# A change to a kernel

A Trainium2 kernel in raw Bass. Each change is traced through the code before it is run; then its result is given, and at the end why.

## The inputs

From the reference program:

~~~python
kernel_name = 'mk_perceiver_d4_seqx_r4_0a58b2'
~~~

The reference program's inputs, by name, type and shape:

~~~text
x: float32 [1, 128, 256]
ctx_768: float32 [1, 12544, 192]
mask_BxS2_bf1: bool [1, 12544]
L0_xattn_Wq: float32 [256, 256]
L0_xattn_Wk: float32 [192, 256]
L0_xattn_Wv: float32 [192, 256]
L0_xattn_Wo: float32 [256, 256]
L0_attn_W_qkv: float32 [768, 256]
L0_attn_b_qkv: float32 [768]
L0_attn_W_out: float32 [256, 256]
L0_attn_b_out: float32 [256]
L0_attn_W_gate: float32 [256, 256]
L0_attn_b_gate: float32 [256]
L0_attn_scale_gain: float32 [11, 16]
L0_attn_W_qscale: float32 [11, 16]
L0_attn_identity_bypass: float32 [16]
L0_ffn_gate_w: float32 [8, 256]
L0_ffn_w_gate: float32 [8, 1024, 256]
L0_ffn_w_up: float32 [8, 1024, 256]
L0_ffn_w_down: float32 [8, 256, 1024]
L1_xattn_Wq: float32 [256, 256]
L1_xattn_bq: float32 [256]
L1_xattn_Wk: float32 [192, 256]
L1_xattn_bk: float32 [256]
L1_xattn_Wv: float32 [192, 256]
L1_xattn_bv: float32 [256]
L1_xattn_Wo: float32 [256, 256]
L1_xattn_bo: float32 [256]
L1_attn_w_qkv: float32 [256, 768]
L1_attn_wo: float32 [256, 256]
L1_attn_lambda_q1: float32 [16]
L1_attn_lambda_q2: float32 [16]
L1_attn_lambda_k1: float32 [16]
L1_attn_lambda_k2: float32 [16]
L1_attn_norm_w: float32 [16, 16]
L1_ffn_router_w: float32 [8, 256]
L1_ffn_w1: float32 [8, 1024, 256]
L1_ffn_b1: float32 [8, 1024]
L1_ffn_w2: float32 [8, 256, 1024]
L1_ffn_b2: float32 [8, 256]
L2_xattn_Wq: float32 [256, 256]
L2_xattn_bq: float32 [256]
L2_xattn_Wk: float32 [192, 256]
L2_xattn_bk: float32 [256]
L2_xattn_Wv: float32 [192, 256]
L2_xattn_bv: float32 [256]
L2_xattn_Wo: float32 [256, 256]
L2_xattn_bo: float32 [256]
L2_attn_wq: float32 [256, 256]
L2_attn_wk: float32 [256, 256]
L2_attn_wv: float32 [256, 256]
L2_attn_wo: float32 [256, 256]
L2_ffn_Ws: float32 [256, 8]
L2_ffn_bs: float32 [8]
L2_ffn_W1: float32 [8, 256, 1024]
L2_ffn_b1: float32 [8, 1024]
L2_ffn_W2: float32 [8, 1024, 256]
L2_ffn_b2: float32 [8, 256]
L3_xattn_Wq: float32 [256, 1024]
L3_xattn_Wk: float32 [192, 1024]
L3_xattn_Wv: float32 [192, 1024]
L3_xattn_Wo: float32 [1024, 256]
L3_xattn_bo: float32 [256]
L3_xattn_q_down: float32 [256, 32]
L3_xattn_q_up: float32 [32, 1024]
L3_xattn_q_alpha: float32 [1]
L3_xattn_k_down: float32 [192, 32]
L3_xattn_k_up: float32 [32, 1024]
L3_xattn_k_alpha: float32 [1]
L3_xattn_v_down: float32 [192, 32]
L3_xattn_v_up: float32 [32, 1024]
L3_xattn_v_alpha: float32 [1]
L3_xattn_o_down: float32 [1024, 32]
L3_xattn_o_up: float32 [32, 256]
L3_xattn_o_alpha: float32 [1]
L3_xattn_Wk_ipa: float32 [192, 1024]
L3_xattn_Wv_ipa: float32 [192, 1024]
L3_attn_w_q: float32 [16, 64, 256]
L3_attn_w_k: float32 [16, 64, 256]
L3_attn_w_v: float32 [16, 64, 256]
L3_attn_w_o: float32 [1024, 256]
L3_ffn_Wg: float32 [256, 8]
L3_ffn_W1: float32 [8, 256, 1024]
L3_ffn_b1: float32 [8, 1024]
L3_ffn_W2: float32 [8, 1024, 256]
L3_ffn_b2: float32 [8, 256]
L3_ffn_Ws1: float32 [256, 1024]
L3_ffn_bs1: float32 [1024]
L3_ffn_Ws2: float32 [1024, 256]
L3_ffn_bs2: float32 [256]
~~~

## The kernel

This version passes the check below. Parts that the changes do not touch are left out, as marked.

~~~python
from contextlib import ExitStack
import numpy as np
import concourse.bass as bass
from concourse import mybir
F32 = mybir.dt.float32
BF16 = mybir.dt.bfloat16
F32R = mybir.dt.float32r
U8 = mybir.dt.uint8
U32 = mybir.dt.uint32
I32 = mybir.dt.int32
ALU = mybir.AluOpType
ACT = mybir.ActivationFunctionType
AX = mybir.AxisListType
T = 128
D = 256
DG = D // 128
H = 16
HD = D // H
C = 192
C1 = C - 128
NK = 12544
CH = 1792
NCH = NK // CH
TPC = CH // 128
SUB = CH // 4
GT = TPC // 2
GW = GT * 128
VW = HD + 1
SEG = 6 * HD
# ... lines 30 to 32 left out
class Stage:
    def __init__(self, nc, ctx, tag):
        self.nc, self.ctx, self.tag, self.sems = nc, ctx, tag, {}
    def sem(self, name):
        if name not in self.sems:
            self.sems[name] = self.nc.alloc_semaphore(f"{self.tag}_{name}")
        return self.sems[name]
    def sb(self, name, shape, dt=F32):
        return self.ctx.enter_context(self.nc.sbuf_tensor(f"{self.tag}_{name}", shape, dt))
# ... lines 42 to 46 left out
    def clear(self):
        self.nc.clear_and_free_semaphores(list(self.sems.values()))
# ... lines 49 to 51 left out
def at_least(eng, sem, value):
    if isinstance(value, int) and value <= 0:
        return
    eng.wait_ge(sem, value)
def chain(eng, sem):
    count = [0]
    def link(ins):
        count[0] += 1
        ins.then_inc(sem, 1)
        eng.wait_ge(sem, count[0])
    return link
def dram(ap, offset, pattern):
    return bass.AP(ap.tensor, offset, pattern)
def bank(g, n, lo=0, hi=BANK):
    return g.ps[:, n * BANK + lo:n * BANK + hi]
def row_view(ap, offset, n, parts=128):
    return dram(ap, offset, [[0, parts], [1, n]])
def norm_vector(dve, g, st, link):
# ... lines 70 to 76 left out
    dve.tensor_copy(g.xnT[:].rearrange("p k t -> p (k t)"), bank(g, 7, 0, D)).then_inc(st.sem("xnT"), 1)
# ... lines 78 to 83 left out
        last = pe.transpose(bank(g, 7, k * 128, k * 128 + 128), g.xn[:, k * 128:k * 128 + 128], g.ident)
# ... lines 85 to 87 left out
        st = Stage(nc, ctx, "setup")
# ... lines 89 to 117 left out
def project_context(nc, g, a):
    NL = 3
    W = CH // 2
    NH = 2 * NCH
    NK2 = NL * DG
    ND = NL * D
    RING = PARTS_RING
    with ExitStack() as ctx:
        st = Stage(nc, ctx, "proj")
        sem, written = st.sem, g.drain.sem
# ... lines 128 to 135 left out
        w_a, w_b = st.sb("w_a", [128, 2, ND]), st.sb("w_b", [128, 2, ND])
        wh_a, wl_a = st.sb("wh_a", [128, 2, ND], F32R), st.sb("wl_a", [128, 2, ND], F32R)
        wh_b, wl_b = st.sb("wh_b", [128, 2, ND], F32R), st.sb("wl_b", [128, 2, ND], F32R)
# ... lines 139 to 145 stand in the diff
        wq = spare[:, 0:DG * D].rearrange("p (k n) -> p k n", k=DG)
        q, qrest = spare[:, DG * D:DG * D + D], spare[:, DG * D + D:DG * D + 2 * D]
        qparts = spare[:, DG * D + 2 * D:DG * D + 2 * D + 3 * D // 2].bitcast(BF16).rearrange("p (i n) -> p i n", i=3)
        late = [("value", i, t) for i in (NH - 2, NH - 1) for t in range(GT)]
        LAST = []
        for i in (NH - 2, NH - 1):
            for n in range(NK2):
# ... lines 153 to 159 stand in the diff
            at = (4 + n % 2 * 2) * BANK
            return g.ps[:, at:at + 2 * BANK].rearrange("p (s c) -> p s c", s=2)[:, :, 0:ND // 2]
        block = st.block()
        @block.sync
        def _(sp):
            def load(i):
                keys = slice(i * W, i * W + W)
                if i >= 2:
                    sp.wait_ge(sem("split"), 2 * (i - 1))
                sp.dma_start(raw_a[i % 2][:], a["ctxT"][0:128, keys]).then_inc(sem(f"ctx{i % 2}"), 16)
                for copy in range(2):
                    sp.dma_start(raw_b[i % 2][copy * C1:copy * C1 + C1, :], a["ctxT"][128:C, keys])\
                      .then_inc(sem(f"ctx{i % 2}"), 16)
            def load_weights(l, w, name, landed):
                cols = slice(l * D, l * D + D)
                sp.dma_start(w_a[:, w, cols], a[f"L{l}_xattn_{name}"][0:128, :]).then_inc(landed, 16)
                for copy in range(2):
                    sp.dma_start(w_b[copy * C1:copy * C1 + C1, w, cols], a[f"L{l}_xattn_{name}"][128:C, :])\
                      .then_inc(landed, 16)
            def store_parts(u):
                i, n = u // NK2, u % NK2
                l, k = n // DG, n % DG
                sp.wait_ge(sem("low"), u + 1)
                dst = dram(g.key_parts, ((l * 3) * D + k * 128) * NK + i * W, [[NK, 128], [D * NK, 3], [1, W]])
                sp.dma_start(dst, parts[u % RING][:]).then_inc(written(f"parts_out{u % RING}"), 16)
# ... lines 185 to 187 left out
            sp.dma_start(wq, a["L0_xattn_Wq"].rearrange("(k p) n -> p k n", p=128)).then_inc(sem("wq"), 16)
# ... lines 189 to 196 left out
            sp.dma_start(dram(g.mask_row, 0, [[NK // 128, 128], [1, NK // 128]]), drop_bf[:])\
              .then_inc(written("mask_out"), 16)
# ... lines 199 to 206 left out
        def _(pe):
            def key_tile(i, n):
                u = i * NK2 + n
                at_least(pe, sem("rest"), u - 1)
                out, p, cols = key_bank(u), i % 2, slice(n * 128, n * 128 + 128)
                for j, (w, x) in enumerate(((wh_a, high_a), (wh_a, low_a), (wl_a, high_a), (wh_b, both_b), (wl_b, both_b))):
# ... lines 213 to 216 left out
            def value_tile(i, t):
                u = i * GT + t
                at_least(pe, sem("values"), u - 1)
                out, p, keys = value_bank(u), i % 2, slice(t * 128, t * 128 + 128)
                for j, (x, w) in enumerate(((high_a, wh_a), (high_a, wl_a), (low_a, wh_a), (both_b, wh_b), (both_b, wl_b))):
                    for s in range(2):
                        last = pe.matmul(out[:, s, :], x[p][:, keys], w[:, 1, s * (ND // 2):(s + 1) * (ND // 2)],
                                         start=(j == 0), stop=(j == 4))
                last.then_inc(sem("value_in_psum"), 1)
            norm_tensor(pe, g, st)
            pe.wait_ge(sem("some"), 1)
# ... lines 228 to 243 stand in the diff
            for t in range(GT):
                value_tile(0, t)
            pe.wait_ge(sem("value_in_psum"), GT)
            for i in range(1, NH - 2):
# ... lines 248 to 253 left out
            pe.wait_ge(sem("split"), 2 * NH)
# ... lines 255 to 257 left out
        def _(act):
            def high(u):
                l, k = u % NK2 // DG, u % DG
                act.wait_ge(sem("key_in_psum"), u + 1)
                at_least(act, written(f"parts_out{u % RING}"), 16 * (u // RING))
                act.activation(parts[u % RING][:, 0, :].rearrange("p (s c) -> p s c", s=2), key_bank(u), ACT.Identity,
                               bias=bk[:, l, k:k + 1]).then_inc(sem("high"), 1)
            def middle(u):
                act.wait_ge(sem("rest"), u + 1)
                act.copy(parts[u % RING][:, 1, :], rest[u % 2][:]).then_inc(sem("middle"), 1)
            def round_context(i):
                act.wait_ge(sem(f"ctx{i % 2}"), 48 * (i // 2 + 1))
                at_least(act, sem("key_in_psum"), NK2 * (i - 1))
                at_least(act, sem("value_in_psum"), GT * (i - 1))
                act.activation(high_a[i % 2][:], raw_a[i % 2][:], ACT.Identity, accum_out=sums[:, 0, i:i + 1])\
                   .then_inc(sem("rounded"), 1)
                act.activation(both_b[i % 2][:], raw_b[i % 2][:], ACT.Identity, accum_out=sums[:, 1, i:i + 1])\
                   .then_inc(sem("rounded"), 1)
            def round_key_weights(l):
                cols = slice(l * D, l * D + D)
                act.wait_ge(sem(f"key_weights{l}"), KEY_LOADS[l])
                act.copy(wh_a[:, 0, cols], w_a[:, 0, cols]).then_inc(sem("key_weights_rounded"), 1)
                act.copy(wh_b[:, 0, cols], w_b[:, 0, cols]).then_inc(sem("key_weights_rounded"), 1)
            def round_value_weights():
                act.wait_ge(sem("value_weights"), 16 * 3 * NL)
                act.copy(wh_a[:, 1, :], w_a[:, 1, :]).then_inc(sem("value_weights_rounded"), 1)
                act.copy(wh_b[:, 1, :], w_b[:, 1, :]).then_inc(sem("value_weights_rounded"), 1)
            def store_values(c, l):
                act.wait_ge(sem("values"), TPC * (c + 1))
# ... lines 287 to 314 stand in the diff
                    u = i * NK2 + n
                    high(u)
                    middle(u - 1)
                    c, l = divmod(STORES.index((i, n)), NL) if (i, n) in STORES else (0, NL)
                    if l < NL:
                        store_values(c, l)
                if i + 2 < NH:
                    round_context(i + 2)
            middle(NH * NK2 - 1)
        @block.vector
        def _(dve):
            link = chain(dve, sem("dve_step"))
            dve.memset(bk[:, 0, :], 0.0).then_inc(sem("bk_zero"), 1)
            dve.memset(values[0][:, :, :, HD:VW], 1.0).then_inc(sem("ones"), 1)
            norm_vector(dve, g, st, link)
            def low_context(i):
                p = i % 2
                dve.wait_ge(sem("rounded"), 2 * i + 2)
                dve.tensor_tensor(low_a[p][:], raw_a[p][:], high_a[p][:], ALU.subtract).then_inc(sem("split"), 1)
                dve.tensor_tensor(both_b[p][C1:, :], raw_b[p][C1:, :], both_b[p][C1:, :], ALU.subtract)\
# ... lines 335 to 337 left out
            dve.tensor_reduce(some[:], maskf[:], AX.X, ALU.add).then_inc(sem("some"), 1)
            dve.wait_ge(sem("mask_count"), 1)
            dve.tensor_scalar(g.any_key[:], bank(g, 6, 0, 1), 0.5, None, ALU.is_gt).then_inc(sem("any_key"), 1)
# ... lines 341 to 366 stand in the diff
                dve.tensor_tensor(qparts[:, 2, :], qrest, qparts[:, 1, :], ALU.subtract).then_inc(sem("qparts"), 1)
            def key_rest(i, n):
                u = i * NK2 + n
                l, k = n // DG, n % DG
                dve.wait_ge(sem("high"), u + 1)
                at_least(dve, sem("low"), u - 1)
                dve.scalar_tensor_tensor(out=rest[u % 2][:].rearrange("p (s c) -> p s c", s=2), in0=key_bank(u),
                                         scalar=bk[:, l, k:k + 1],
                                         in1=parts[u % RING][:, 0, :].rearrange("p (s c) -> p s c", s=2),
                                         op0=ALU.add, op1=ALU.subtract).then_inc(sem("rest"), 1)
# ... lines 377 to 400 stand in the diff
            dve.wait_ge(written("query_out"), 16)
            dve.memset(values[1][:, :, :, HD:VW], 1.0).then_inc(sem("ones"), 1)
            dve.wait_ge(sem("ones"), 2)
            for i in range(1, NH - 2):
# ... lines 405 to 410 left out
                (key_rest if kind == "key" else take_value)(i, n)
            dve.tensor_reduce(g.ctx_sum[:], sums[:], AX.X, ALU.add)
# ... lines 413 to 418 stand in the diff
                pool.tensor_tensor(p[:, 2, :], rest[u % 2][:], p[:, 1, :], ALU.subtract).then_inc(sem("low"), 1)
PRODUCTS = (0, 1, 2, 0, 1, 0), (0, 0, 0, 1, 1, 2)
def plain_copy(pool, g, out, in_):
    return pool.tensor_tensor(out, in_, g.zeros[:, 0:in_.shape[1]], ALU.add)
# ... lines 423 to 430 stand in the diff
    WIN = CH // 2
    DEEP = 3
    RING = DEEP * NCH
# ... lines 434 to 436 left out
    NG = NU * TPC // GROUP
    HELD = 4 * TPC
    EDGES = [-(-c * TPC // 4) * 4 for c in range(NCH)] + [NCH * TPC]
    BURSTS = {c: (EDGES[c], EDGES[c + 1]) for c in range(NCH)}
    PAIRS, HALVES = ((0, 2), (2, 2), (4, 2), (6, 1)), ((0, 4), (4, 3))
    def groups(h):
        return HALVES if h > 1 else PAIRS
    def fills(h):
        return 1 if h < 2 else h // DEEP + (1 if h % DEEP == 2 else 0)
    def stage(nc, g, a):
        with ExitStack() as ctx:
            st = Stage(nc, ctx, name)
            sem = st.sem
            if masked:
                st.adopt(g.drain)
            if not masked:
# ... lines 453 to 455 left out
                qparts = st.sb("qparts", [128, 3, DG, T], BF16)
            tops = st.sb("tops", [T, 2, 2 * NCH + 1])
            maxrest = st.sb("maxrest", [T, 1])
            maxparts = [st.sb(f"maxparts{i}", [T, 32], BF16) for i in range(2)]
            max_rows = [st.sb(f"max_rows{i}", [T, 32], BF16) for i in range(2)]
            q_stack = st.sb("q_stack", [128, H, T], BF16)
            keys = st.sb("keys", [128, RING, CH], BF16)
            tiles = st.sb("tiles", [128, H, T])
            values = st.sb("values", [128, RING, TPC, VW])
            probs = st.sb("probs", [128, HELD * 128])
            neg_all, acc = g.neg_all, g.acc
# ... lines 467 to 476 left out
            gathered = bank(g, 2, 0, H * VW)
            def stack_rows(eng, row):
# ... lines 479 to 494 stand in the diff
                           [[H * TPC * VW, 128], [128 * H * TPC * VW, n], [1, TPC * VW]])
                eng.dma_start(values[:, slot:slot + n, :, :].rearrange("p n t e -> p n (t e)"), src)\
                   .then_inc(sem(f"values{h % DEEP}_{c}"), 16)
            @block.sync
            def _(sp):
                def fill_keys(h, c, n):
                    slot, landed = h % DEEP * NCH + c, sem(f"fill{h % DEEP}_{c}" if h > 1 else f"first{h}_{c}")
                    for row, part in enumerate(KEY_ROWS):
                        src = dram(g.key_parts, ((layer * 3 + part) * D + h * HD) * NK + c * CH,
                                   [[NK, HD], [1, n * CH]])
                        dst = keys[row:SEG:6, slot:slot + n, :].rearrange("p n k -> p (n k)")
                        sp.dma_start(dst, src).then_inc(landed, 16)
                if masked:
                    for c, n in PAIRS:
# ... lines 509 to 519 stand in the diff
                    for c, n in PAIRS:
                        fill_keys(0, c, n)
                    for c, n in PAIRS:
                        fill_keys(1, c, n)
                        if c == 0:
                            ones_rows(sp, 0, RING, sem("key_rows"))
                for h in range(2, H + 1):
                    for c, n in HALVES:
                        if h < H:
                            if h >= DEEP:
                                sp.wait_ge(sem("scores"), -(-((h - DEEP) * NCH + c + n) * TPC // GROUP))
                            fill_keys(h, c, n)
# ... lines 532 to 535 left out
            def _(pe):
                if not masked:
                    norm_tensor(pe, g, st)
                    pe.wait_ge(sem(f"ahead{layer}_wq"), 16 * 3)
                    pe.wait_ge(sem("xnT"), 1)
                    for k in range(DG):
                        for j in range(DG):
                            last = pe.matmul(bank(g, k, 0, T), g.wq[:, j, k * 128:k * 128 + 128], g.xnT[:, j, :],
                                             start=(j == 0), stop=(j == DG - 1))
                    last.then_inc(sem("q_in_psum"), 1)
# ... lines 546 to 552 stand in the diff
                    if masked and w == 0 and v == 2 * NCH:
                        pe.wait_ge(sem("late_rows"), 32)
                    if w == 0 and c in dict(groups(h)):
                        pe.wait_ge(sem(f"fill{h % DEEP}_{c}" if h > 1 else f"first{h}_{c}"), 96 * fills(h))
                    at_least(pe, sem("maxed"), n - 1)
                    for s in range(2):
                        key = w * WIN + s * (WIN // 2)
                        last = pe.matmul(top_slot(n)[:, s, :], q_stack[0:P1, h, :],
                                         keys[0:P1, v % RING, key:key + WIN // 2], start=True, stop=True)
                    last.then_inc(sem("top"), 1)
                def scores(k):
                    h = (k * GROUP + GROUP - 1) // (NCH * TPC)
                    pe.wait_ge(sem("shifted"), 4 * (h + 1))
                    if k == 0:
                        pe.wait_ge(sem("key_rows"), 16)
                    at_least(pe, sem("probs"), k - 2)
                    for i in range(GROUP):
                        tile = k * GROUP + i
                        u, key = tile // TPC, tile % TPC * 128
                        last = pe.matmul(score_bank(k)[:, i * 128:i * 128 + 128], keys[0:P2, u % RING, key:key + 128],
                                         q_stack[0:P2, u // NCH, :], start=True, stop=True, skip_group_check=True)
                    last.then_inc(sem("scores"), 1)
                def sums(u):
# ... lines 576 to 581 left out
                    pe.wait_ge(sem("probs"), -(-(h * NCH * TPC + end) // GROUP))
                    half = max(c for c, _ in HALVES if c * TPC < end)
                    pe.wait_ge(sem(f"values{h % DEEP}_{half}"), 16 * (h // DEEP + 1))
                    for t in range(first, end):
                        row, at = 32 * (t % 4), (h * NCH * TPC + t) % HELD * 128
                        last = pe.matmul(sum_bank[row:row + VW, :], values[:, (h * NCH + t // TPC) % RING, t % TPC, :],
                                         probs[:, at:at + 128], start=(t < 4), stop=(t >= NCH * TPC - 4),
                                         skip_group_check=True)
                    last.then_inc(sem("sums"), 1)
                def gather(heads):
                    for h in heads:
                        pe.wait_ge(sem("tiles"), h + 1)
                        pe.matmul(gathered[:, h * VW:h * VW + VW], tiles[:, h, :], g.sel[:, 0:VW],
                                  start=True, stop=True, skip_group_check=True).then_inc(sem("gathered"), 1)
# ... lines 596 to 616 left out
            def _(act):
                if masked:
                    act.wait_ge(g.drain.sem("query_out"), 16)
                else:
                    act.wait_ge(sem("qparts"), 1)
                    act.dma_start(dram(g.query_parts, 0, [[T, 128], [D * T, 3], [128 * T, DG], [1, T]]), qparts[:])\
# ... lines 623 to 625 left out
                    stack_rows(act, row)
                if masked:
                    act.wait_ge(g.drain.sem("mask_out"), 16)
# ... lines 629 to 641 stand in the diff
                    act.activation(group_probs(k), score_bank(k), ACT.Exp).then_inc(sem("probs"), 1)
                def copy_tiles(h):
                    act.wait_ge(sem("sums"), NCH * (h + 1))
                    act.copy(tiles[:, h, :], sum_bank).then_inc(sem("tiles"), 1)
                for u in range(NU):
                    k = (u * TPC + GROUP // 2) // GROUP
                    exp(k)
                    exp(k + 1)
                    exp(k + 2)
                    if u % 2 == 0:
                        exp(k + 3)
# ... lines 653 to 658 stand in the diff
                if not masked:
                    norm_gpsimd(pool, g, st)
                    pool.wait_ge(sem("rstd"), 1)
                if masked:
                    pool.memset(q_stack[96:128, :, :], 0.0).then_inc(sem("stack_zero"), 1)
                    pool.wait_ge(sem("stack_zero"), 1)
                for i in range(2):
                    link(pool.memset(maxparts[i][:], 1.0))
# ... lines 667 to 673 stand in the diff
                    pool.wait_ge(sem("split"), n + 2)
                    plain_copy(pool, g, parts[:, 1:2], maxrest[:]).then_inc(sem("split"), 1)
                    pool.wait_ge(sem("split"), n + 3)
                    pool.tensor_tensor(parts[:, 2:3], maxrest[:], parts[:, 1:2], ALU.subtract)\
                        .then_inc(sem("maxparts"), 1)
                    pool.wait_ge(sem("maxparts"), h + 1)
                def place(h):
                    pool.wait_ge(sem("turned"), h + 1)
                    for i in range(4):
                        pool.tensor_copy(q_stack[96:100, h, 32 * i:32 * i + 32], max_rows[h % 2][32 * i:32 * i + 4, :])\
# ... lines 684 to 689 left out
            def _(dve):
                link = chain(dve, sem("dve_step"))
                if not masked:
                    norm_vector(dve, g, st, link)
                    dve.wait_ge(sem("q_in_psum"), 1)
# ... lines 695 to 701 left out
                    dve.tensor_tensor(qparts[:, 2], qrest[:, 0], qparts[:, 1], ALU.subtract).then_inc(sem("qparts"), 1)
# ... lines 703 to 713 left out
                def turn_max(h):
                    dve.wait_ge(sem("maxparts"), h + 1)
                    at_least(dve, sem("shifted"), 4 * (h - 1))
                    dve.transpose(max_rows[h % 2][:], maxparts[h % 2][:]).then_inc(sem("turned"), 1)
# ... lines 718 to 728 left out
def stacked_cross_attention(layer, clamped=False):
    masked, biased = layer == 0, layer > 0
    FLOOR = -CLAMP if clamped else -1e20 if masked else -3.4e38
    P1 = SEG + 4 if masked else SEG
    P2 = SEG + 4 if masked else SEG + 3
    name = f"L{layer}_xattn"
    LOADS = 5 if masked else 4
    STACK = 16 * (7 if masked else 6)
    AHEAD = 2
    def stage(nc, g, a):
        with ExitStack() as ctx:
            st = Stage(nc, ctx, name + ("_clip" if clamped else ""))
            sem = st.sem
            wq, bq = st.sb("wq", [128, DG, D]), st.sb("bq", [128, DG])
            q = st.sb("q", [128, DG, T])
            qrest = st.sb("qrest", [128, 2, DG, T])
            qparts = st.sb("qparts", [128, 3, DG, T], BF16)
            q_top = st.sb("q_top", [128, H, T], BF16)
            q_shift = st.sb("q_shift", [128, H, T], BF16)
            keys = st.sb("keys", [128, H, CH], BF16)
            values = st.sb("values", [128, H, TPC, VW])
# ... lines 750 to 753 left out
            maxparts = [st.sb(f"maxparts{i}", [T, 4], BF16) for i in range(2)]
# ... lines 755 to 757 left out
            neg_all, acc = g.neg_all, g.acc
# ... lines 759 to 761 left out
            if clamped:
                max_rows = st.sb("max_rows", [4, T], BF16)
                low = st.sb("low", [128, T])
# ... lines 765 to 776 left out
            def _(sp):
                def fill(c, h):
                    for part, at, copies in ((0, 0, 3), (1, 3, 2), (2, 5, 1)):
                        src = dram(g.key_parts, ((layer * 3 + part) * D + h * HD) * NK + c * CH,
                                   [[NK, HD], [0, copies], [1, CH]])
                        sp.dma_start(keys[at * HD:(at + copies) * HD, h, :], src).then_inc(sem(f"head{h}"), 16)
# ... lines 783 to 785 left out
                    src = dram(g.values, layer * g.layer_values + (c * (128 * H) + h) * (TPC * VW),
# ... lines 787 to 789 left out
                sp.dma_start(wq[:], a[f"{name}_Wq"].rearrange("(k p) n -> p k n", p=128)).then_inc(sem("wq"), 16)
                if biased:
                    for k in range(DG):
                        sp.dma_start(bq[:, k:k + 1], dram(a[f"{name}_bq"], 128 * k, [[1, 128], [1, 1]]))\
                          .then_inc(sem("wq"), 16)
# ... lines 795 to 805 left out
                sp.wait_ge(sem("qparts"), 1)
                for part in range(3):
                    sp.dma_start(dram(g.query_parts, part * D * T, [[T, 128], [128 * T, DG], [1, T]]),
                                 qparts[:, part, :, :]).then_inc(sem("qparts_out"), 16)
                sp.wait_ge(sem("qparts_out"), 48)
                for at, copies in ((0, 3), (3, 2), (5, 1)):
                    for part in range(copies):
                        src = dram(g.query_parts, part * D * T, [[T, HD], [HD * T, H], [1, T]])
                        sp.dma_start(q_top[at * HD + part:(at + copies) * HD:copies, :, :], src)\
                          .then_inc(sem("stack"), 16)
                if masked:
                    sp.wait_ge(sem("top_zero"), 1)
                    sp.dma_start(q_top[SEG + 3:SEG + 4, :, :],
                                 g.ones_bf[0:1, :].unsqueeze(1).to_broadcast([1, H, T]))\
                      .then_inc(sem("stack"), 16)
# ... lines 821 to 829 left out
            def _(pe):
                norm_tensor(pe, g, st)
                pe.wait_ge(sem("wq"), 16 * (3 if biased else 1))
                pe.wait_ge(sem("xnT"), 1)
# ... lines 834 to 837 left out
                last.then_inc(sem("q_in_psum"), 1)
# ... lines 839 to 842 left out
                pe.wait_ge(sem("stack"), STACK)
# ... lines 844 to 851 left out
                def turn_max(u, h):
                    pe.wait_ge(sem("maxparts"), u + 1)
                    at_least(pe, sem("part_out"), u - 2)
                    if clamped:
                        at_least(pe, sem("low"), u)
                    pe.transpose(small_bf, maxparts[h % 2][:], g.ident_bf[:]).then_inc(sem("max_turned"), 1)
# ... lines 858 to 907 left out
                                pe.wait_ge(sem("low"), u + 2)
# ... lines 909 to 959 left out
            def _(pool):
# ... lines 961 to 971 left out
                def split(u, h):
# ... lines 973 to 976 left out
                    parts = maxparts[h % 2]
# ... lines 978 to 984 left out
                        .then_inc(sem("maxparts"), 1)
# ... lines 986 to 1034 left out
                dve.wait_ge(sem("q_in_psum"), 1)
# ... lines 1036 to 1044 left out
                dve.tensor_tensor(qparts[:, 2], qrest[:, 0], qparts[:, 1], ALU.subtract).then_inc(sem("qparts"), 1)
# ... lines 1046 to 1066 left out
                           .then_inc(sem("low"), 1)
                def clamp(u, gr):
                    dve.wait_ge(sem("scores"), 2 * u + gr + 1)
                    dve.wait_ge(sem("low"), u + 1)
# ... lines 1071 to 1104 left out
                dve.wait_ge(sem("stack"), STACK)
# ... lines 1106 to 1119 left out
    landed = g.ahead[layer].sem("wq")
# ... lines 1121 to 1123 left out
def finish_cross_attention(layer):
# ... lines 1125 to 1135 left out
                whole, least = st.sb("whole", [T, H]), st.sb("least", [T, 1])
# ... lines 1137 to 1202 left out
        st = Stage(nc, ctx, "clip_guard")
        sem = st.sem
# ... lines 1205 to 1227 left out
ID = H * DH3
IG = ID // 128
# ... lines 1230 to 1232 left out
TW = 2 * C + 2
def wide_buffers(nc, g, ctx):
    def sb(name, shape, dt=F32):
        return ctx.enter_context(nc.sbuf_tensor(f"wide_{name}", shape, dt))
# ... lines 1237 to 1244 left out
def load_chunk(sp, g, a, c, sem):
    keys = slice(c * CH, c * CH + CH)
# ... lines 1247 to 1249 left out
    src = dram(a["ctx"], c * CH * C, [[C, 128], [128 * C, TPC], [1, C]])
    sp.dma_start(g.tok[:], src).then_inc(sem, 16)
def split_context(pool, g, slot, sem, at):
# ... lines 1253 to 1258 left out
    low = g.both_b[C1:, slot, :]
    pool.tensor_tensor(low, g.ctx_b[C1:, :], low, ALU.subtract).then_inc(sem, 1)
    pool.wait_ge(sem, at + 4)
def split_tokens(pool, g, slot, sem, at):
    high, low = g.tokens[:, slot, :, 0:C], g.tokens[:, slot, :, C + 2:TW]
# ... lines 1264 to 1267 left out
def absorbed_queries(nc, g, a):
    n = "L3_xattn_"
    with ExitStack() as ctx:
        st = Stage(nc, ctx, "L3_q")
        sem = st.sem
        wq, wkT = st.sb("wq", [128, DG, ID]), st.sb("wkT", [128, IG, C])
# ... lines 1274 to 1312 left out
        def _(pe):
            norm_tensor(pe, g, st)
            pe.wait_ge(sem("loads"), LOADS)
            pe.wait_ge(sem("xnT"), 1)
# ... lines 1317 to 1339 left out
                pe.matmul(out, q_up[:, cols], qd[:], start=False, stop=True).then_inc(sem("q_in_psum"), 1)
# ... lines 1341 to 1362 left out
            for h in range(H):
# ... lines 1364 to 1367 left out
                pe.matmul(out[:, 0:T], wkT[rows, i, 0:128], qT[rows, i, :], start=True, stop=True,
                          skip_group_check=True)
# ... lines 1370 to 1425 left out
                dve.wait_ge(sem("q_in_psum"), i + 1)
# ... lines 1427 to 1459 left out
def absorbed_cross_attention(nc, g, a):
    with ExitStack() as ctx:
        st = Stage(nc, ctx, "L3_units")
        sem = st.sem
        raw = [st.sb(f"raw{i}", [T, CH]) for i in range(2)]
        high = [st.sb(f"high{i}", [128, GW], F32R) for i in range(2)]
        low = [st.sb(f"low{i}", [128, GW], F32R) for i in range(2)]
# ... lines 1467 to 1495 left out
                at_least(pe, sem("low"), 2 * (u - 1) + gr + 1)
# ... lines 1497 to 1502 left out
                pe.wait_ge(sem("low"), 2 * u + gr + 1)
# ... lines 1504 to 1538 left out
                act.copy(high[gr][:], turned_banks(gr)).then_inc(sem("high"), 1)
# ... lines 1540 to 1582 left out
                dve.wait_ge(sem("high"), 2 * u + gr + 1)
                dve.tensor_tensor(low[gr][:], turned_banks(gr), high[gr][:], ALU.subtract).then_inc(sem("low"), 1)
# ... lines 1585 to 1614 left out
def finish_absorbed(nc, g, a):
    n = "L3_xattn_"
    with ExitStack() as ctx:
        st = Stage(nc, ctx, "L3_out")
        sem = st.sem
# ... lines 1620 to 1633 left out
        def _(pe):
            pe.wait_ge(sem("o"), 1)
            for h in range(H + 1):
# ... lines 1637 to 1642 left out
                if h > 0:
# ... lines 1644 to 1648 left out
                    last = pe.matmul(b, oT_b[j % 2][:], g.wv_b[:, cols], start=False, stop=True,
                                     skip_group_check=True)
# ... lines 1651 to 1705 left out
    def __init__(self, st, n, width, lhsT, rhs, value, mask=None):
        self.st, self.n, self.nb, self.width = st, n, n // 4, width
# ... lines 1708 to 1715 left out
        sem, nb = self.st.sem, self.nb
# ... lines 1717 to 1740 left out
        sem = self.st.sem
# ... lines 1742 to 1763 left out
        sem, nb = self.st.sem, self.nb
# ... lines 1765 to 1783 left out
    sem = st.sem
    pe.wait_ge(sem("attn"), 1)
    for k in range(DG):
        last = pe.transpose(bank(g, base, k * 128, k * 128 + 128), src[:, k * 128:k * 128 + 128], g.ident)
# ... lines 1788 to 1790 left out
        last = pe.matmul(bank(g, base + 1, 0, D), srcT[:, k, :], w[:, k, :], start=(k == 0), stop=(k == DG - 1))
    last.then_inc(sem("y"), 1)
def add_projected(dve, g, st, srcT, base):
    sem = st.sem
# ... lines 1795 to 1802 left out
        st = Stage(nc, ctx, "L1_attn")
        sem = st.sem
# ... lines 1805 to 1830 left out
            pe.wait_ge(sem("xnT"), 1)
# ... lines 1832 to 1905 left out
        st = Stage(nc, ctx, "L2_attn")
        sem = st.sem
# ... lines 1908 to 1930 left out
            pe.wait_ge(sem("xnT"), 1)
# ... lines 1932 to 1990 left out
def causal_attention(nc, g, a):
    n = "L3_attn_"
    with ExitStack() as ctx:
        st = Stage(nc, ctx, "L3_attn")
        sem = st.sem
        wq, wk, wv = (st.sb(f"w{i}", [128, DG, ID]) for i in "qkv")
# ... lines 1997 to 2013 left out
            pe.wait_ge(sem("xnT"), 1)
# ... lines 2015 to 2095 left out
        st = Stage(nc, ctx, "L0_attn")
        sem = st.sem
# ... lines 2098 to 2101 left out
        bypass = st.sb("bypass", [T, 5, H])
# ... lines 2103 to 2128 left out
            pe.wait_ge(sem("xnT"), 1)
# ... lines 2130 to 2242 left out
FF = 1024
FG = FF // 128
# ... lines 2245 to 2247 left out
def expert_ffn(layer, router, w1, w2, w_up=None, router_bias=None, b1=None, b2=None, shared=None, picks=None,
# ... lines 2249 to 2253 left out
    def stage(nc, g, a):
        with ExitStack() as ctx:
# ... lines 2256 to 2266 left out
                over, same, lower = (st.sb(x, [T, E, E]) for x in ("over", "same", "lower"))
# ... lines 2268 to 2289 left out
            def _(sp):
                def load(e, par, name1, name2, nameup=None, at=None):
                    at = e if at is None else at
                    at_least(sp, sem("inner_in_psum"), 2 * e - 2)
                    for buf, name in ((w1_buf, name1), (up_buf, nameup)):
                        if name:
                            src = dram(a[n + name], at * (D * FF), [[FF, 128], [128 * FF, DG], [1, FF]])
                            sp.dma_start(buf[par][:], src).then_inc(sem(f"w1_{par}"), 16)
                    at_least(sp, sem("back"), 2 * e - 2)
                    src = dram(a[n + name2], at * (D * FF), [[D, 128], [128 * D, FG], [1, D]])
# ... lines 2300 to 2323 left out
                pe.wait_ge(sem("xnT"), 1)
# ... lines 2325 to 2355 left out
                    pe.wait_ge(sem("xnT"), 1)
# ... lines 2357 to 2417 left out
            def _(dve):
# ... lines 2419 to 2430 left out
                dve.tensor_scalar(probs[:], probs[:], top[:], None, ALU.subtract).then_inc(sem("logits_shifted"), 1)
# ... lines 2432 to 2522 left out
def build(nc, a, out, stages=None):
    with ExitStack() as ctx:
        g = Shared()
        def sb(name, shape, dt=F32):
            return ctx.enter_context(nc.sbuf_tensor(name, shape, dt))
        g.ps = ctx.enter_context(nc.psum_tensor("psum", [128, 8 * BANK], F32))
        g.x, g.xn, g.xnT = sb("x", [T, D]), sb("xn", [T, D]), sb("xnT", [128, DG, T])
# ... lines 2530 to 2538 left out
        g.drain = Stage(nc, ctx, "written")
        g.ahead = {layer: Stage(nc, ctx, f"ahead{layer}") for layer in (1, 2)}
        g.ctx_sum = sb("ctx_sum", [128, 2])
        g.key_parts = nc.dram_tensor("key_parts", (3, 3, D, NK), BF16, kind="Internal").ap()
        g.layer_values = H * NCH * 128 * TPC * VW
        g.values = nc.dram_tensor("values_scratch", (3, NCH, 128, H, TPC * VW), F32, kind="Internal").ap()
        g.query_parts = nc.dram_tensor("query_parts", (3, D, T), BF16, kind="Internal").ap()
        g.mask_row = nc.dram_tensor("mask_row", (1, NK), BF16, kind="Internal").ap()
        g.ones_row = nc.dram_tensor("ones_row", (1, NK), BF16, kind="Internal").ap()
        g.acc, g.neg_all = sb("acc", [T, H, VW]), sb("neg_all", [T, H])
# ... lines 2549 to 2555 stand in the diff
        store(nc, g, out)
def store(nc, g, out):
    with ExitStack() as ctx:
        st = Stage(nc, ctx, "store")
        block = st.block()
        @block.sync
# ... lines 2562 to 2570 stand in the diff
    "x2": streamed_cross_attention(2), "x2out": finish_cross_attention(2),
    "a2": rotary_attention, "f2": expert_ffn(2, **EXPERTS[2]),
    "x3": layer3_cross_attention, "a3": causal_attention, "f3": expert_ffn(3, **EXPERTS[3]),
# ... lines 2574 to 2606 left out
~~~

## The check

Each version is built for the chip and then run in the instruction-level simulator with its race detector on. The run must end, and the outputs must be finite and agree with the reference within bounds. A version can fail by a data race, a semaphore race, a deadlock, NaN or inf, wrong values, a read of memory that it has not written, or a refusal by the build. The simulator fills memory that was never written with NaN and refuses most reads of bytes that still belong to an earlier tile.

## Change 1, to the kernel above

~~~diff
--- before.py
+++ after.py
@@ -139,7 +139,7 @@
         bk = st.sb("bk", [128, NL, DG])
         parts = [st.sb(f"parts{i}", [128, 3, W], BF16) for i in range(RING)]
         rest = [st.sb(f"rest{i}", [128, W]) for i in range(2)]
-        values = [st.sb(f"values{i}", [128, NL * H, TPC, VW]) for i in range(2)]
+        values = [g.held, st.sb("values1", [128, NL * H, TPC, VW])]
         sums = st.sb("sums", [128, 2, NH])
         KEY_LOADS = [16 * (3 + (2 if l else 0)) for l in range(NL)]
         spare = values[1][:].rearrange("p h t e -> p (h t e)")
@@ -153,7 +153,7 @@
                 LAST.append(("key", i, n))
                 LAST.extend(late[:2])
                 del late[:2]
-        STORES = [(2 * c + 2, n) for c in range(NCH - 1) for n in (1, 3, 5)] + [(NH - 1, n) for n in (2, 3, 4)]
+        STORES = [(2 * c + 2, n) for c in range(NCH - 1) for n in (1, 3, 5)] + [(NH - 1, 2)]
         def key_bank(n):
             return g.ps[:, (n % 2) * 2 * BANK:(n % 2 + 1) * 2 * BANK].rearrange("p (s c) -> p s c", s=2)[:, :, 0:W // 2]
         def value_bank(n):
@@ -228,16 +228,15 @@
             pe.matmul(bank(g, 6, 0, 1), g.ones[:], some[:], start=True, stop=True).then_inc(sem("mask_count"), 1)
             pe.wait_ge(sem("split"), 2)
             for n in range(NK2):
-                pe.wait_ge(sem("key_weight_parts"), 2 * (n // DG + 1))
+                pe.wait_ge(sem(f"key_weight_parts{n // DG}" if n >= DG else "key_weight_parts"), 2)
                 key_tile(0, n)
-                if n == 1:
-                    pe.wait_ge(sem("wq"), 16)
-                    pe.wait_ge(sem("xnT"), 1)
-                    for k in range(DG):
-                        for j in range(DG):
-                            last = pe.matmul(bank(g, 4, k * T, k * T + T), wq[:, j, k * 128:k * 128 + 128],
-                                             g.xnT[:, j, :], start=(j == 0), stop=(j == DG - 1), skip_group_check=True)
-                    last.then_inc(sem("q_in_psum"), 1)
+            pe.wait_ge(sem("wq"), 16)
+            pe.wait_ge(sem("xnT"), 1)
+            for k in range(DG):
+                for j in range(DG):
+                    last = pe.matmul(bank(g, 4, k * T, k * T + T), wq[:, j, k * 128:k * 128 + 128],
+                                     g.xnT[:, j, :], start=(j == 0), stop=(j == DG - 1), skip_group_check=True)
+            last.then_inc(sem("q_in_psum"), 1)
             pe.wait_ge(sem("q"), 1)
             pe.wait_ge(sem("drop"), 1)
             pe.wait_ge(sem("value_weight_parts"), 2)
@@ -287,28 +286,26 @@
                 dst = dram(g.values, l * g.layer_values + c * 128 * H * TPC * VW,
                            [[H * TPC * VW, 128], [1, H * TPC * VW]])
                 src = values[c % 2][:, l * H:l * H + H, :, :].rearrange("p h t e -> p (h t e)")
-                act.dma_start(dst, src).then_inc(written(f"values_out{c % 2}"), 16)
+                act.dma_start(dst, src).then_inc(written(f"values_out{l}_{c % 2}"), 16)
             act.dma_start(mask8[:], a["mask"].rearrange("(p n) -> p n", p=128)).then_inc(sem("mask"), 16)
             act.dma_start(w_a[:, 0, 0:D], a["L0_xattn_Wk"][0:128, :]).then_inc(sem("key_weights0"), 16)
             for copy in range(2):
                 act.dma_start(w_b[copy * C1:copy * C1 + C1, 0, 0:D], a["L0_xattn_Wk"][128:C, :])\
                    .then_inc(sem("key_weights0"), 16)
             round_context(0)
-            round_key_weights(0)
+            for l in range(NL):
+                round_key_weights(l)
             act.wait_ge(sem("bk_zero"), 1)
             for n in range(NK2):
                 high(n)
                 if n > 0:
                     middle(n - 1)
-                if n < NL - 1:
-                    round_key_weights(n + 1)
-                if n == 2:
+                if n == 1:
                     round_value_weights()
-                    act.wait_ge(sem("qparts"), 1)
-                    act.dma_start(dram(g.query_parts, 0, [[T, 128], [D * T, 3], [128 * T, DG], [1, T]]),
-                                  qparts.rearrange("p i (k t) -> p i k t", k=DG)).then_inc(written("query_out"), 16)
-                if n == 4:
-                    round_context(1)
+            round_context(1)
+            act.wait_ge(sem("qparts"), 1)
+            act.dma_start(dram(g.query_parts, 0, [[T, 128], [D * T, 3], [128 * T, DG], [1, T]]),
+                          qparts.rearrange("p i (k t) -> p i k t", k=DG)).then_inc(written("query_out"), 16)
             round_context(2)
             for i in range(1, NH):
                 for n in range(NK2):
@@ -341,26 +338,16 @@
             dve.wait_ge(sem("any_key"), 1)
             link(dve.tensor_scalar(drop[:], maskf[:], -1.0, BIG, ALU.add, ALU.mult))
             dve.tensor_scalar(drop_bf[:], drop[:], g.any_key[:], None, ALU.mult).then_inc(sem("drop"), 1)
-            def low_key_weights(l):
-                cols = slice(l * D, l * D + D)
-                dve.wait_ge(sem("key_weights_rounded"), 2 * l + 1)
-                dve.tensor_tensor(wl_a[:, 0, cols], w_a[:, 0, cols], wh_a[:, 0, cols], ALU.subtract)\
-                   .then_inc(sem("key_weight_parts"), 1)
-                dve.wait_ge(sem("key_weights_rounded"), 2 * l + 2)
-                dve.tensor_tensor(wl_b[:, 0, cols], w_b[:, 0, cols], wh_b[:, 0, cols], ALU.subtract)\
-                   .then_inc(sem("key_weight_parts"), 1)
-            def low_value_weights():
-                dve.wait_ge(sem("value_weights_rounded"), 1)
-                dve.tensor_tensor(wl_a[:, 1, :], w_a[:, 1, :], wh_a[:, 1, :], ALU.subtract)\
-                   .then_inc(sem("value_weight_parts"), 1)
-                dve.wait_ge(sem("value_weights_rounded"), 2)
-                dve.tensor_tensor(wl_b[:, 1, :], w_b[:, 1, :], wh_b[:, 1, :], ALU.subtract)\
+            def low_value_weights(i, w, high, low):
+                dve.wait_ge(sem("value_weights_rounded"), i + 1)
+                dve.tensor_tensor(low[:, 1, :], w[:, 1, :], high[:, 1, :], ALU.subtract)\
                    .then_inc(sem("value_weight_parts"), 1)
             def query():
                 dve.wait_ge(sem("q_in_psum"), 1)
                 dve.wait_ge(sem("any_key"), 1)
                 dve.tensor_scalar(q, bank(g, 4, 0, D), g.any_key[:], HD ** -0.5, ALU.mult, ALU.mult).then_inc(sem("q"), 1)
                 dve.wait_ge(sem("q"), 1)
+            def split_query():
                 link(dve.tensor_copy(qparts[:, 0, :], q))
                 link(dve.tensor_tensor(qrest, q, qparts[:, 0, :], ALU.subtract))
                 link(dve.tensor_copy(qparts[:, 1, :], qrest))
@@ -377,24 +364,30 @@
             def take_value(i, t):
                 c = i // 2
                 if i % 2 == 0 and t == 0:
-                    at_least(dve, written(f"values_out{c % 2}"), 16 * NL * (c // 2))
+                    for l in range(NL):
+                        at_least(dve, written(f"values_out{l}_{c % 2}"), 16 * (c // 2))
                 dve.wait_ge(sem("value_in_psum"), i * GT + t + 1)
                 out = values[c % 2][:, :, i % 2 * GT + t, 0:HD].rearrange("p (s n) d -> p s n d", s=2)
                 dve.tensor_copy(out, value_bank(i * GT + t).rearrange("p s (n d) -> p s n d", d=HD))\
                    .then_inc(sem("values"), 1)
+            dve.wait_ge(sem("key_weights_rounded"), 1)
+            dve.tensor_tensor(wl_a[:, 0, 0:D], w_a[:, 0, 0:D], wh_a[:, 0, 0:D], ALU.subtract)\
+               .then_inc(sem("key_weight_parts"), 1)
+            dve.wait_ge(sem("key_weights_rounded"), 2)
+            dve.tensor_tensor(wl_b[:, 0, 0:D], w_b[:, 0, 0:D], wh_b[:, 0, 0:D], ALU.subtract)\
+               .then_inc(sem("key_weight_parts"), 1)
             low_context(0)
-            low_key_weights(0)
             dve.wait_ge(sem("bk_zero"), 1)
             dve.wait_ge(sem("ones"), 1)
             for n in range(NK2):
                 key_rest(0, n)
-                if n < NL - 1:
-                    low_key_weights(n + 1)
-                if n == 1:
-                    query()
+                if n == 2:
+                    low_value_weights(0, w_a, wh_a, wl_a)
                 if n == 3:
-                    low_value_weights()
+                    low_value_weights(1, w_b, wh_b, wl_b)
+            query()
             low_context(1)
+            split_query()
             for t in range(GT):
                 take_value(0, t)
             low_context(2)
@@ -413,6 +406,12 @@
         @block.gpsimd
         def _(pool):
             norm_gpsimd(pool, g, st)
+            for l in range(1, NL):
+                cols = slice(l * D, l * D + D)
+                for i, (w, high, low) in enumerate(((w_a, wh_a, wl_a), (w_b, wh_b, wl_b))):
+                    pool.wait_ge(sem("key_weights_rounded"), 2 * l + i + 1)
+                    pool.tensor_tensor(low[:, 0, cols], w[:, 0, cols], high[:, 0, cols], ALU.subtract)\
+                        .then_inc(sem(f"key_weight_parts{l}"), 1)
             for u in range(NH * NK2):
                 pool.wait_ge(sem("middle"), u + 1)
                 p = parts[u % RING]
@@ -423,8 +422,9 @@
 def streamed_cross_attention(layer):
     masked, biased = layer == 0, layer > 0
     FLOOR = -1e20 if masked else -3.4e38
-    P1 = SEG + 4 if masked else SEG
-    P2 = SEG + 4 if masked else SEG + 3
+    FIRST = 1 if masked else 0
+    P1 = SEG + FIRST
+    P2 = P1 + 3
     name = f"L{layer}_xattn"
     STACK = 16 * (7 if masked else 6)
     KEY_ROWS, QUERY_ROWS = (0, 0, 0, 1, 1, 2), (0, 1, 2, 0, 1, 0)
@@ -479,16 +479,17 @@
                 src = dram(g.query_parts, QUERY_ROWS[row] * D * T, [[T, HD], [HD * T, H], [1, T]])
                 eng.dma_start(q_stack[row:SEG:6, :, :], src).then_inc(sem("stack"), 16)
             def ones_rows(eng, slot, n, landed):
-                eng.dma_start(keys[SEG:SEG + 3, slot:slot + n, :], dram(g.ones_row, 0, [[0, 3], [0, n], [1, CH]]))\
+                eng.dma_start(keys[P1:P2, slot:slot + n, :], dram(g.ones_row, 0, [[0, 3], [0, n], [1, CH]]))\
                    .then_inc(landed, 16)
             def mask_rows(eng, slot, landed):
-                eng.dma_start(keys[SEG + 3:SEG + 4, slot:slot + NCH, :],
+                eng.dma_start(keys[SEG:P1, slot:slot + NCH, :],
                               dram(g.mask_row, 0, [[NK, 1], [CH, NCH], [1, CH]])).then_inc(landed, 16)
-            def drained(eng):
+            def parts_drained(eng):
                 for r in range(PARTS_RING):
                     eng.wait_ge(g.drain.sem(f"parts_out{r}"), 16 * 2 * NCH)
-                for r in range(2):
-                    eng.wait_ge(g.drain.sem(f"values_out{r}"), 16 * 3 * len(range(r, NCH, 2)))
+            def values_drained(eng, l, ring):
+                for r in ring:
+                    eng.wait_ge(g.drain.sem(f"values_out{l}_{r}"), 16 * len(range(r, NCH, 2)))
             def fill_values(eng, h, c, n):
                 slot = h % DEEP * NCH + c
                 src = dram(g.values, layer * g.layer_values + (c * 128 * H + h) * TPC * VW,
@@ -509,11 +510,11 @@
                         for r in range(DG):
                             sp.wait_ge(g.drain.sem(f"parts_out{r}"), 16 * 2 * (c + n))
                         fill_keys(0, c, n)
+                    for c, n in PAIRS:
+                        fill_keys(1, c, n)
                         if c == 0:
                             ones_rows(sp, 0, 2 * NCH, sem("key_rows"))
-                    for c, n in PAIRS:
-                        fill_keys(1, c, n)
-                    drained(sp)
+                    parts_drained(sp)
                     ones_rows(sp, 2 * NCH, NCH, sem("late_rows"))
                     mask_rows(sp, 2 * NCH, sem("late_rows"))
                 else:
@@ -546,7 +547,6 @@
                     pe.wait_ge(sem("q"), DG)
                 pe.wait_ge(sem("stack"), STACK)
                 if masked:
-                    pe.wait_ge(sem("key_rows"), 16)
                     pe.wait_ge(sem("mask_rows"), 32)
                 def top(v, w):
                     h, c, n = v // NCH, v % NCH, 2 * v + w
@@ -629,13 +629,22 @@
                     for p in range(2):
                         mask_rows(act, p * NCH, sem("mask_rows"))
                     act.wait_ge(sem("stack_zero"), 1)
-                    act.dma_start(q_stack[SEG + 3:SEG + 4, :, :],
+                    act.dma_start(q_stack[SEG:P1, :, :],
                                   g.ones_bf[0:1, :].unsqueeze(1).to_broadcast([1, H, T]))\
                        .then_inc(sem("stack"), 16)
-                    drained(act)
-                act.wait_ge(sem("stack"), STACK)
+                    parts_drained(act)
+                    values_drained(act, 0, range(2))
+                else:
+                    act.wait_ge(sem("stack"), STACK)
                 for c, n in HALVES:
                     fill_values(act, 0, c, n)
+                if masked:
+                    for l in range(1, 3):
+                        dst = dram(g.values, l * g.layer_values + (NCH - 1) * 128 * H * TPC * VW,
+                                   [[H * TPC * VW, 128], [1, H * TPC * VW]])
+                        src = g.held[:, l * H:l * H + H, :, :].rearrange("p h t e -> p (h t e)")
+                        act.dma_start(dst, src).then_inc(g.drain.sem(f"values_out{l}_0"), 16)
+                        values_drained(act, l, (1,))
                 def exp(k):
                     act.wait_ge(sem("scores"), k + 1)
                     at_least(act, sem("sums"), -(-(k * GROUP + GROUP - HELD) // TPC))
@@ -653,6 +662,9 @@
                     if u % NCH == 0 and u > 0:
                         copy_tiles(u // NCH - 1)
                 copy_tiles(H - 1)
+                if masked:
+                    for l in range(1, 3):
+                        values_drained(act, l, (0,))
             @block.gpsimd
             def _(pool):
                 link = chain(pool, sem("pool_step"))
@@ -667,7 +679,7 @@
                 def split(h):
                     pool.wait_ge(sem("negmax"), h + 1)
                     at_least(pool, sem("turned"), h - 1)
-                    m, n, parts = neg_all[:, h:h + 1], 3 * h, maxparts[h % 2]
+                    m, n, parts = neg_all[:, h:h + 1], 3 * h, maxparts[h % 2][:, FIRST:FIRST + 3]
                     plain_copy(pool, g, parts[:, 0:1], m).then_inc(sem("split"), 1)
                     pool.wait_ge(sem("split"), n + 1)
                     pool.tensor_tensor(maxrest[:], m, parts[:, 0:1], ALU.subtract).then_inc(sem("split"), 1)
@@ -2549,7 +2561,7 @@
         run = {name for name in ORDER} if stages is None else set(stages)
         setup(nc, g, a)
         for name, stage in ORDER.items():
-            if name == "x0":
+            if name == "x0out":
                 g.wq, g.bq = sb("wq", [128, DG, D]), sb("bq", [128, DG])
             if name in run:
                 stage(nc, g, a)
@@ -2562,9 +2574,13 @@
         def _(sp):
             sp.dma_start(out.rearrange("b t d -> (b t) d"), g.x[:]).then_inc(st.sem("out"), 16)
             sp.wait_ge(st.sem("out"), 16)
+def first_cross_attention(nc, g, a):
+    with ExitStack() as ctx:
+        g.held = ctx.enter_context(nc.sbuf_tensor("held", [128, 3 * H, TPC, VW], F32))
+        project_context(nc, g, a)
+        streamed_cross_attention(0)(nc, g, a)
 ORDER = {
-    "project": project_context,
-    "x0": streamed_cross_attention(0), "x0out": finish_cross_attention(0),
+    "x0": first_cross_attention, "x0out": finish_cross_attention(0),
     "a0": wavelet_mixing, "f0": expert_ffn(0, **EXPERTS[0]),
     "x1": guarded_cross_attention, "x1out": finish_cross_attention(1),
     "a1": differential_attention, "f1": expert_ffn(1, **EXPERTS[1]),
~~~

### Trace

1. Hunks in order.
- `values[0]` becomes `g.held`, owned outside the project stage.
- `STORES` drops (13,3) and (13,4).
- PE: per-layer names `key_weight_parts{l}`; the query matmul moves after all six key tiles.
- ACT: semaphores `values_out{l}_{p}`; all key weights are rounded first; `round_context(1)` and the query store move after the loop.
- DVE: key splits for layer 0 only; value splits at n==2 and 3; `query` and `split_query` separate.
- Pool: splits the key weights of layers 1 and 2.
- Streamed stage: mask row at 96 and ones rows at 97..99 when masked; `drained` is divided; `key_rows` wait leaves the PE prologue; two late value stores from `held`; `parts` view begins at `FIRST`.
- Build: `g.wq`/`g.bq` are allocated at `x0out`; `first_cross_attention` wraps two stages.

2. `STORES` indexing. c=0..5 give entries 0..17, and (13,2) is entry 18, so `divmod(18, 3)` = (6, 0). Chunk 6 layer 0 is stored from `values[0]`, which is `held`. Layers 1 and 2 of chunk 6 are left for the streamed stage, whose dst uses `NCH - 1` and whose src is `g.held[:, l*H:l*H+H]`. Together all 21 stores are present.

3. Value semaphores. For each l, parity 0 gets c=0,2,4,6 = 64 and parity 1 gets c=1,3,5 = 48. `take_value` at c=2 waits 16 on each of the three, at c=6 waits 48. One store per name is in flight at a time, so no increment of a later store can fill an earlier wait. `values_drained(act, 0, range(2))` waits 64 and 48; l=1,2 wait 48 on parity 1, then 64 on parity 0 at the end. These counts are exact.

4. Is `held` complete when ACT issues the late stores? `store_values(6, 0)` waited `values` at 98 on ACT itself, which covers every `take_value`. The ones memset precedes those on DVE, with `dve.wait_ge(sem("ones"), 1)`. `held` is released only after the streamed stage, whose ACT ends with the waits on 64.

5. Start-up, run by hand. ACT: `round_context(0)`, then the key weights raise `key_weights_rounded` to 6, gated only by loads. DVE takes 1 and 2, raises `key_weight_parts` to 2, then `low_context(0)` raises `split` to 2. Pool waits 3,4 and 5,6, raising `key_weight_parts1` and `2` to 2. PE n=0,1 waits the plain name; n=2,3 the 1; n=4,5 the 2. Every name has two increments from one engine. Pool begins its `low` loop after these, and ACT needs nothing from it before 6 is reached.

6. Does PE see the high halves too? It reads `wh_a`, `wh_b`. The second split is issued after the wait on the second rounding, so a count of 2 implies both. DVE reads `bk` for layers 1 and 2 after `high` u+1, which ACT raised after its `KEY_LOADS[l]` wait of 80. The removed DVE waits are thus replaced.

7. Is the middle of the start-up circular? ACT n=1 rounds the value weights after `middle(0)`, before `high(2)`; DVE wants them at n=2, after `key_rest(0, 2)`, which needs `high(2)`. After n=5, PE does the query matmul into bank 4 while key banks are 0..3; value tiles use 4..7 only after `pe.wait_ge(sem("q"), 1)`. DVE `query()` raises `q`. ACT `round_context(1)` raises `rounded` to 4, so DVE `low_context(1)` runs, then `split_query` raises `qparts`, which ACT awaits next. ACT `round_context(2)` waits 6 key tiles and 7 value tiles; PE produces them with DVE `take_value(0, t)`. DVE then `low_context(2)` on `rounded` 6. No cycle.

8. `spare` lies in `values[1]`. `wq` is read before `q`; `qparts` leaves by `query_out`; DVE waits that before `memset(values[1]...)` and before chunk 1. Unchanged protection.

9. Pool's operands: `tensor_tensor` subtract, SBUF fp32 and F32R, output F32R, start partition 0, no PSUM. The Trainium skill forbids GpSimd only PSUM here, and says nothing against that output type. `split_context` already does such a subtract on Pool, though its buffer's dtype is not printed.

10. Row order. Masked: P1=97, P2=100. keys row 96 holds the mask, 97..99 ones; q_stack row 96 holds ones, 97..99 the max parts. `maxparts` is memset to 1.0 and `parts` covers columns 1..3, so column 0 stays 1.0 and `place` copies 1.0 to row 96 and the parts to 97..99. Unmasked: FIRST=0, P1=96, P2=99, as before.

11. Can `top` read unfinished ones rows? It reads `keys[0:P1]`, rows 0..96, and waits `mask_rows` 32. `scores(0)` waits `key_rows` 16 before rows 97..99. Slots 14..20 wait `late_rows` 32 at v=14, ahead of head 2's scores on PE. `place(h)` writes row 96 only after the max of head h, hence after its tops; `STACK` is still awaited by PE, so ACT's removed wait leaves the DMA ordered before `place`.

12. Do new tiles overwrite project buffers still being stored? Offsets after `held`: five context pairs 35840, six weight tiles 36864, so `parts` starts near 72.7 KB (hidden mask tiles may push it later). `PARTS_RING` of 6 fits the counts; `parts` ends near 105 KB, `rest` near 112 KB, `values1` near 158 KB. Streamed: keys begin near 4.6 KB, slots 0..13 end near 54.8 KB, keys end near 80 KB, tiles 88 KB, values 108 KB, probs 136.7 KB. Early fills stay below `parts`; late slots follow `parts_drained(sp)`; `fill_values` follows `parts_drained(act)`; probs overlay `values1`, and `exp` follows the parity-1 waits of all three layers. SP's lost value waits guard nothing it writes.

13. The base shifts by about 2 KB because `g.wq` is no longer below the streamed tiles. A source still in flight near offset 0, `drop_bf` of `mask_out`, might then lie under q_stack before ACT waits `mask_out`. Its allocation and any earlier wait are in lines left out. `g.wq` use in the printed lines is under `if not masked`.

14. Space. Project's total is unchanged: 45696 moves to `held`. Its own tiles are about 203.5 KB, and that version fitted, so globals are small; streamed needs about 136.7 + 45.7 = 182 KB, leaving over 20 KB for a few hidden tiles.

15. Clearing: every drain name has its full count awaited in the adopting stage. Forecast: a pass. The riskiest new access is `probs` over `values1` beside the late stores, closed by `values_drained(act, l, (1,))` before the first `exp`; the residue is the hidden placement of `drop_bf`.

Verdict before the run: it passes the check (chance of passing: 80 in 100).

### Result

The version failed with a data race.

~~~text
RaceCondition: Single-core race (core 0)
READ(values_scratch) without proper synchronization with prior op WRITE(values_scratch) that updates written_values_out0_1 to 48, but this READ only waited on written_values_out0_1 >= 32. Both are SDMA packets (numbered per (queue, engine) ring, over the whole run, in the order their producers registered them): prior is packets on HWDGE queue of Activation (qActDynamicHW) engines 0,1,2,3,4,5,6,7,8,9,10,11,12,13,14,15 (#20 on engine 0); current is packets on HWDGE queue of SP (qSPDynamicHW) engines 0,1,2,3,4,5,6,7,8,9,10,11,12,13,14,15 (#213 on engine 0): different DMA queues, and nothing but a [cut]
Prior Instruction I-2878 : ACT DMACopy wait:S[proj_values]>=84 out=[dt.float32@values_scratch_set+2437120:[[3808, 128], [1, 3808]]] in=[dt.float32@proj_values1_set:[[11424, 128], [1, 3808]]] queue=qActDynamicHW mode=Copy oob_is_err=True cce_op=AluOpType.bypass single_packet=False ant_dge_precooked=True  update:S[written_values_out0_1]+=16
Current Instruction I-3786 :  SP DMACopy out=[dt.float32@L0_xattn_values_set+2618:[[4998, 128], [238, 3], [1, 238]]] in=[dt.float32@values_scratch_set+1949934:[[3808, 128], [487424, 3], [1, 238]]] queue=qSPDynamicHW mode=Copy oob_is_err=True cce_op=AluOpType.bypass single_packet=False ant_dge_precooked=True  update:S[L0_xattn_values1_4]+=16
~~~

## Trying a fix

The message, cut after "nothing but a", sets ACT's store at 2437120 = 5 * 487424, chunk 5 of layer 0, against SP's load at 1949934 = 4 * 487424 + 238, head 1, three chunks from 4. It is `fill_values` with `sem("values1_4")`, so it includes chunk 5; its SP call is likely in left-out lines 532 to 535. That store is the third on `values_out0_1`, raising it to 48. The seen 32 matches DVE's wait for chunk 5, `16 * (c // 2)`. The old `drained(sp)` awaited the value stores too; its replacement `parts_drained(sp)` does not. Step 12 judged those waits by SP's writes, not its reads. SP needs both layer 0 totals, 64 and 48, before its value loads. ACT already has them before its own fills, and awaits layers 1 and 2 before the stage ends.

~~~diff
--- before.py
+++ after.py
@@ -516,4 +516,5 @@
                             ones_rows(sp, 0, 2 * NCH, sem("key_rows"))
                     parts_drained(sp)
+                    values_drained(sp, 0, range(2))
                     ones_rows(sp, 2 * NCH, NCH, sem("late_rows"))
                     mask_rows(sp, 2 * NCH, sem("late_rows"))
~~~

SP will have seen 64 on `values_out0_0` and 48 on `values_out0_1` before any value load, which covers all seven layer 0 chunks. All those stores are issued in the project stage, so the wait cannot close a cycle, and layers 1 and 2 stay overlapped. No space changes. The remaining risk is a second fault hidden by the first, such as the placement of `drop_bf` or the late stores from `held`; the printed waits cover the latter. Chance of passing: 84 in 100.

The patched version passed the check.

The run confirms that SP lacked the layer 0 value totals; the patched version was not run on a chip. The patch cures the fault. It orders slightly more than the fault needs: `ones_rows` and `mask_rows` for the late slots now also wait for value stores that they do not read, so the wait could likely stand after them. Placing SP's `fill_values` call in lines 532 to 535 was a guess. The run reported no other fault.

## Why change 1 failed

The deciding rule is in the Trainium skill's DMA page: a DMA that reads what an earlier DMA wrote must wait for that DMA's full completion semaphore, since neither a queue nor an engine orders the two. Before the change, the single helper `drained(sp)` made SP wait for the value stores of both parities as well as for the `parts_out` stores. A chip could read stale values here (not run); the time that usually elapses is no guarantee.

The trace in hindsight. Step 12 went wrong in what it concluded from "SP's lost value waits guard nothing it writes". By its own offsets that holds for writes, but it does not make the waits needless. The step tested them against writes only and placed `fill_values` behind `parts_drained(act)` alone, so SP's reads of `g.values` went untested. Step 15's "every drain name has its full count awaited in the adopting stage" is true, but for the value stores the wait is on ACT. A wait on ACT reaches SP only through something that ACT signals later and SP awaits, directly or by way of another engine, and by the message nothing of the kind precedes this read. Step 15's forecast of a pass, with only the placement of `drop_bf` left open, was therefore false.

The printed code pointed to the reader. `fill_values` takes an `eng` argument, and its source is `g.values`. ACT's printed calls fill head 0 only, while PE waits on `values{h % DEEP}_{half}` for every head. SP's loop runs `range(2, H + 1)` yet guards `fill_keys` with `if h < H`, so its last trip does something other than fill keys, likely for the head before. SP thus had to be suspected of reading `g.values`, with no value wait of its own left.

To carry over. When a shared drain helper is split among engines, list for each engine the DRAM it reads as well as the memory it overwrites, and make sure that each such read comes after a wait for the full count of the stores it reads from, either on that engine or on another whose later signal that engine awaits.
